# A change to a kernel

A Trainium2 kernel in raw Bass. Each change is traced through the code before it is run; then its result is given, and at the end why.

## The inputs

The reference program's inputs, by name, type and shape:

~~~text
L0_attn_x: float32 [8, 1024, 512]
L0_attn_Wd_q_w: float32 [512, 256]
L0_attn_Wd_q_b: float32 [256]
L0_attn_Wu_q_w: float32 [256, 512]
L0_attn_Wu_q_b: float32 [512]
L0_attn_Wq_r_w: float32 [256, 512]
L0_attn_Wq_r_b: float32 [512]
L0_attn_Wk_r_w: float32 [512, 512]
L0_attn_Wk_r_b: float32 [512]
L0_attn_Wd_kv_w: float32 [512, 256]
L0_attn_Wd_kv_b: float32 [256]
L0_attn_Wu_k_w: float32 [256, 512]
L0_attn_Wu_k_b: float32 [512]
L0_attn_Wu_v_w: float32 [256, 512]
L0_attn_Wu_v_b: float32 [512]
L0_attn_Wo_w: float32 [512, 512]
L0_attn_Wo_b: float32 [512]
L0_ffn_W_r: float32 [512, 512]
L0_ffn_W_k: float32 [512, 512]
L0_ffn_W_v: float32 [512, 512]
L0_ffn_mu_r: float32 [512]
L0_ffn_mu_k: float32 [512]
~~~

## The kernel

This version passes the check below. Parts that the changes do not touch are left out, as marked.

~~~python
import itertools
from contextlib import ExitStack
import concourse.bass as bass
from concourse import mybir
F32 = mybir.dt.float32
F32R = mybir.dt.float32r
ALU = mybir.AluOpType
ACT = mybir.ActivationFunctionType
AX = mybir.AxisListType.X
B, S, D, H = 8, 1024, 512, 16
DL = 256
HD = D // H
P = 128
FC = D // P
LC = DL // P
HG = P // HD
NG = B * FC
CH = 512
TPC = CH // P
CPB = S // CH
TR = 2
KT = S // P
# ... lines 23 to 25 left out
def is_first(c):
    return type(c) is int and c == 0
def fold_block(nc, sem, t, w, att, drams, x_v, x_in, x_loaded, ln):
    (wdq_d, wdkv_d, wuq_d, wqr_d, wuk_d, wuv_d, wkr_d, bdq_d, bdkv_d, buq_d, bqr_d, buk_d, bkr_d, buv_d,
     cos_d, sin_d, ident_d) = drams
    with ExitStack() as ctx:
        def sb(name, shape, dt=F32):
            return ctx.enter_context(nc.sbuf_tensor(name, shape, dt))
# ... lines 34 to 110 left out
                    m = nc.tensor.transpose(ps_t[:, f % TR, s * P:(s + 1) * P], x[:, s, f * P:(f + 1) * P], t["ident"][:])
# ... lines 112 to 168 left out
        def _(dve):
            def low(i, dst, src, hi):
                dve.wait_ge(hi_done, i + 1)
                nc.vector.tensor_tensor(dst, src, hi, ALU.subtract).then_inc(lo_done, 1)
# ... lines 173 to 178 left out
                nc.vector.tensor_tensor(w["k_lo"][:, c, 0:HD], ps_a[(FC + c) % 2][:, 0:HD], w["k_hi"][:, c, 0:HD], ALU.subtract)
                dve.wait_ge(k_sum, c + 1)
                nc.vector.tensor_tensor(w["k_lo"][:, c, HD:D], k_full[:, c % 2, HD:D], w["k_hi"][:, c, HD:D],
                                        ALU.subtract).then_inc(lo_done, 1)
# ... lines 183 to 239 left out
R3 = 3
NQ = S // CH
QT = CH // P
ROWS = 3 * HD
MR = 4
HALF_TILES = HG * QT
KCS = S // CH
def tiles(half, first, last):
    return [(half, j, kc) for j in range(first, last) for kc in range(KCS)]
USE = tiles(0, 0, HALF_TILES) + tiles(1, 0, 1) + [(0, HALF_TILES, 0)] + tiles(1, 1, HALF_TILES) + [(1, HALF_TILES, 0)]
USES = len(USE)
STEPS = USES
ROWS_AT = [USE.index((half, HALF_TILES, 0)) for half in range(2)]
# ... lines 253 to 262 stand in the diff
        for qc in range(NQ):
            sp.dma_start(att["q"][r][part * HD:(part + 1) * HD, qc, :, :].bitcast(F32),
                         src[n, :, qc * CH:(qc + 1) * CH].rearrange("(a p) t -> p a t", p=HD)).then_inc(att["loaded"][r], 16)
    for part, src in enumerate((kh_d, kh_d, kl_d)):
# ... lines 267 to 269 left out
def max_product(nc, pe, att, banks, ident, m, r, loads, u):
    half, j, kc = USE[u]
    bank = banks[BANK[u]]
# ... lines 273 to 276 left out
        nc.tensor.transpose(bank[0:HALF_TILES, 0:P], att["row_max"][:, half, :], ident[:]).then_inc(att["m_scored"], 1)
# ... lines 278 to 281 left out
    nc.tensor.matmul(bank[:, :], att["q"][r][0:ROWS, half, h, q * P:(q + 1) * P],
                     att["k"][r][0:ROWS, h, kc * CH:(kc + 1) * CH], start=True, stop=True).then_inc(att["m_scored"], 1)
def max_reduce(nc, dve, att, banks, m, u):
    half, j, kc = USE[u]
    bank = banks[BANK[u]]
# ... lines 287 to 295 stand in the diff
    if j == HALF_TILES - 1 and kc == KCS - 1:
        dve.wait_ge(att["m_read"], m * USES + u + 1)
        nc.vector.reduce_max(row_max[:, half, :], part_max[:, half, :, :], AX).then_inc(att["m_rows"], 1)
def stack_max(sp, held, att, n, r, half):
# ... lines 300 to 306 stand in the diff
    NI = len(ITEMS)
    STORED = 2 * FC
    PLAIN = STORED - 2
    RING = 4
# ... lines 311 to 314 left out
    with ExitStack() as ctx:
        def sb(name, shape, dt=F32):
            return ctx.enter_context(nc.sbuf_tensor(name, shape, dt))
# ... lines 318 to 333 left out
        ps_p = [ctx.enter_context(nc.psum_tensor(f"ps_p{i}", [P, CH], F32)) for i in range(RING)]
# ... lines 335 to 348 left out
        stored = [sem(f"stored{i}") for i in range(RING)]
# ... lines 350 to 353 left out
        def _(sp):
            def body(i, last):
# ... lines 356 to 361 left out
                for par in range(CPB):
# ... lines 363 to 367 left out
                    cs = slice(par * CH, (par + 1) * CH)
# ... lines 369 to 404 left out
                    m = nc.tensor.transpose(ps_t[f % TR][:, s * P:(s + 1) * P], x_in[par][:, s, f * P:(f + 1) * P], t["ident"][:])
# ... lines 406 to 505 left out
        def _(pool):
# ... lines 507 to 511 left out
            def body(i, last):
                for par in range(CPB):
                    c = i * CPB + par
                    cs = slice(par * CH, (par + 1) * CH)
# ... lines 516 to 533 left out
        def _(dve):
# ... lines 535 to 558 left out
            def low(c, n):
                kind, g = ITEMS[n]
                bias = t["bq"] if kind == "q" else t["bk"]
                dve.wait_ge(hi_done, c * STORED + n + 1)
                nc.vector.scalar_tensor_tensor(st_lo[:, n % RING, :], ps_p[n % RING][:, :], bias[:, g:g + 1],
                                               st_hi[:, n % RING, :], ALU.add, ALU.subtract).then_inc(lo_done, 1)
# ... lines 565 to 626 left out
            body(0, False)
# ... lines 628 to 634 stand in the diff
    UT = KB * HG
    TILES = UNITS * UT
    SR = 3
    PR = 3
    ADDS = ROUNDS + 1
# ... lines 640 to 645 left out
    def is_last(n):
        return type(n) is int and n == NG - 1
    def place(e):
        return e + (e >= L_AT) + (e >= L_AT + ROUNDS * UT)
    def l_place(n, qc):
        return RUN if is_last(n) and qc == NQ - 1 else L_AT + (qc + 1) * HALF_RUN
    def taken(n, v):
        if is_first(n):
            return v + (v < L_AT)
        return n * RUN + v
# ... lines 656 to 663 stand in the diff
        pairs = sb("pairs", [P, ROUNDS, HG, CH])
        o_sb = sb("o_sb", [P, NQ, CH])
        l_sb = sb("l_sb", [P, NQ, CH])
        ps_s = [ctx.enter_context(nc.psum_tensor(f"ps_s{i}", [P, CH], F32)) for i in range(SR)]
# ... lines 668 to 672 left out
        pv_done = sem("pv_done")
        pair_done = sem("pair_done")
# ... lines 675 to 682 stand in the diff
                step(n // R3, n % R3, n)
        @block.sync
        def _(sp):
            def store_o(n, qc):
                sp.wait_ge(o_out, n * NQ + qc + 1)
                sp.sem_inc(held, 1)
                sp.dma_start(o_d[n, :, qc * CH:(qc + 1) * CH], o_sb[:, qc, :]).then_inc(o_stored[qc], 16)
            def store_l(n, qc):
# ... lines 691 to 706 stand in the diff
                if not is_last(n):
                    stack_max(sp, held, att, n + 1, (r + 1) % R3, 1)
            load_group(sp, att, scratch, 1, 1)
            for r in range(1, R3):
                sp.dma_start(ks[r][ROWS:ROWS + 1, :, :].bitcast(F32),
                             ks[0][ROWS:ROWS + 1, :, :].bitcast(F32)).then_inc(rows_set, 16)
# ... lines 713 to 720 stand in the diff
        SPREAD_FIRST = [[0] * (UT + 1) if u < 2 else [2, 1, 1, 2, 1, 1, 2, 1, 0] for u in range(UNITS)]
        SPREAD_FIRST[UNITS - 1][UT] = 1
# ... lines 723 to 725 left out
        def _(pe):
# ... lines 727 to 751 left out
            def sums(n, qc):
# ... lines 753 to 802 left out
        def _(act):
            def take_o(n, qc):
                act.wait_ge(pv_done, n * UNITS + (qc + 1) * ROUNDS)
                if not is_first(n):
                    act.wait_ge(o_stored[qc], 16 * n)
                nc.scalar.copy(o_sb[:, qc, :], ps_o[:, :]).then_inc(o_out, 1)
            def take_l(n, qc):
                v = l_place(n, qc)
                act.wait_ge(sum_done, (n * NQ + qc + 1) * SUMS)
# ... lines 812 to 817 stand in the diff
                        take_o(n, 0)
                    if u == ROUNDS + 2:
                        take_l(n, 0)
                    if u == 1 and not is_first(n):
                        take_o(n - 1, 1)
                    if u == 2 and not is_first(n):
                        take_l(n - 1, 1)
                    if u >= PR or not is_first(n):
# ... lines 826 to 831 stand in the diff
                                             ACT.Exp, scale=SCALE).then_inc(exped, 1)
                if is_last(n):
# ... lines 834 to 837 left out
        def _(pool):
            def step(i, r, n):
                for u in range(UNITS):
# ... lines 841 to 860 left out
                    if w == 3:
                        pool.wait_ge(pair_done, h * ADDS + 4)
                        nc.gpsimd.tensor_tensor(pairs[:, 3, :, :], pairs[:, 2, :, :], pairs[:, 3, :, :],
                                                ALU.add).then_inc(pair_done, 1)
            rounds(step)
# ... lines 866 to 921 stand in the diff
        ln_step = sem("mix_ln_step")
# ... lines 923 to 925 left out
        xT_done = sem("xT_done")
        half_set = sem("mix_half_set")
# ... lines 928 to 933 stand in the diff
        xr_done = sem("xr_done")
        xrh_done = sem("xrh_done")
        xrl_done = sem("xrl_done")
# ... lines 937 to 942 left out
        gate_done = sem("gate_done")
        v_done = sem("mix_v_done")
        gated = sem("gated")
# ... lines 946 to 962 stand in the diff
            with eng.Fori(1, last_i) as i:
                body(i, False)
# ... lines 965 to 998 stand in the diff
                    c = i * CPB + par
# ... lines 1000 to 1014 stand in the diff
# ... lines 1015 to 1035 left out
                        m = nc.tensor.transpose(ps_t[f][:, s * P:(s + 1) * P], xn[:, s, f * P:(f + 1) * P], t["ident"][:])
                    m.then_inc(transposed, 1)
            def body(i, last):
                for par in range(CPB):
                    c = i * CPB + par
                    more = not (last and par == CPB - 1)
# ... lines 1042 to 1047 stand in the diff
                        else:
                            pe.wait_ge(gated, (c - 1) * TPC + g + 1)
                        gs = slice(g * P, (g + 1) * P)
# ... lines 1051 to 1056 stand in the diff
                    if more:
                        transposes(c + 1)
                    pe.wait_ge(kal_done, c * FC + FC)
                    for s in range(TPC):
                        pe.wait_ge(gate_done, c * TPC + s + 1)
                        by_token(s, ka_hi, ka_lo, "v").then_inc(v_done, 1)
# ... lines 1063 to 1075 stand in the diff
                    act.wait_ge(wo_done, c * TPC)
                nc.scalar.copy(o_hi[:], o_in[:]).then_inc(oh_done, 1)
            def x_T(c, par, batch):
                for f in range(FC):
                    act.wait_ge(transposed, c * FC + f + 1)
                    if f == 0 and (type(c) is not int or c >= 2):
# ... lines 1082 to 1088 stand in the diff
                    act.wait_ge(k_done, c * FC)
                nc.scalar.copy(xk_hi[:], mixed[:]).then_inc(xkh_done, 1)
                act.wait_ge(xr_done, c + 1)
                if not is_first(c):
                    act.wait_ge(r_done, c * TPC)
                nc.scalar.copy(xr_hi[:], diff[:]).then_inc(xrh_done, 1)
            def body(i, last):
                for par in range(CPB):
# ... lines 1097 to 1103 left out
                    for g in range(FC):
                        act.wait_ge(k_done, c * FC + g + 1)
                        if g >= RELU or not is_first(c):
                            act.wait_ge(kal_done, c * FC + g + 1 - RELU)
                        nc.scalar.activation(relu[:, g % RELU, :], ps_p[g][:, :], ACT.Relu).then_inc(relu_done, 1)
                        if g >= 1:
                            square_hi(g - 1)
                    square_hi(FC - 1)
# ... lines 1112 to 1131 stand in the diff
        def _(pool):
            nc.gpsimd.memset(xT[0][:, :, 0:1], 0.0).then_inc(zero_done, 1)
            nc.gpsimd.memset(minus_half[:], -0.5).then_inc(half_set, 1)
            pool.wait_ge(half_set, 1)
            pool.wait_ge(small_loaded, 16 * 3)
            def inv_std(c):
                pool.wait_ge(ln_step, c * 3 + 3)
                nc.gpsimd.tensor_tensor(rstd[:, :], rstd[:, :], minus_half[:, :], ALU.pow).then_inc(rstd_done, 1)
# ... lines 1140 to 1146 stand in the diff
            def add_bias(c, par, s):
                if s == 0:
                    pool.wait_ge(x_loaded, 16 * (c + 1))
                nc.gpsimd.tensor_tensor(xs[par][:, s, :], x_in[:, s, :], bo[:, :], ALU.add).then_inc(xb_done, 1)
# ... lines 1151 to 1156 left out
            def body(i, last):
                for par in range(CPB):
# ... lines 1159 to 1171 left out
                    if two_more:
                        o_low(c + 2)
                    if more:
# ... lines 1175 to 1190 stand in the diff
        @block.vector
        def _(dve):
# ... lines 1193 to 1199 stand in the diff
                    dve.wait_ge(xb_done, c * TPC + s + 1)
                    dve.wait_ge(wo_done, c * TPC + s + 1)
                    nc.vector.tensor_tensor(x[:, s, :], ps_p[s][:, :], x[:, s, :], ALU.add).then_inc(x1_done, 1)
# ... lines 1203 to 1220 left out
            def shift(c, par, batch, free_bank=lambda s: None):
                dve.wait_ge(xT_done, c * FC + FC)
                if par == 0:
                    dve.wait_ge(zero_done, 1)
                else:
                    dve.wait_ge(edge_done, batch + 1)
                cur, prev = xT[par][:, :, 1:CH + 1], xT[par][:, :, 0:CH]
                nc.vector.tensor_tensor(diff[:], cur, prev, ALU.subtract).then_inc(diff_done, 1)
                dve.wait_ge(diff_done, c + 1)
                for f in range(FC):
                    v = nc.vector.scalar_tensor_tensor(mixed[:, f, :], diff[:, f, :], mu_k[:, f:f + 1], prev[:, f, :],
                                                       ALU.mult, ALU.add)
                    if f == 1:
                        free_bank(0)
                v.then_inc(xk_done, 1)
                for f in range(FC):
                    if f in (0, 2):
                        free_bank(1 + f // 2)
                    v = nc.vector.scalar_tensor_tensor(diff[:, f, :], diff[:, f, :], mu_r[:, f:f + 1], prev[:, f, :],
# ... lines 1240 to 1245 stand in the diff
                dve.wait_ge(xrh_done, c + 1)
                nc.vector.tensor_tensor(xr_lo[:], diff[:], xr_hi[:], ALU.subtract).then_inc(xrl_done, 1)
            def body(i, last):
                for par in range(CPB):
                    c = i * CPB + par
                    more = not (last and par == CPB - 1)
                    def square_lo(g):
                        dve.wait_ge(kah_done, c * FC + g + 1)
                        nc.vector.tensor_tensor(ka_lo[:, g, :], relu[:, g % RELU, :], ka_hi[:, g, :],
                                                ALU.subtract).then_inc(kal_done, 1)
                    if more:
                        norm(c + 1, 1 - par)
                    for g in range(FC):
# ... lines 1259 to 1287 stand in the diff
    def scratch(name, shape, dt):
        return nc.dram_tensor(name, shape, dt, kind="Internal").ap()
    qk = [scratch(n, (B, FC, P, S), F32) for n in ("q_hi_scratch", "q_lo_scratch", "k_hi_scratch", "k_lo_scratch")]
    v_s = scratch("v_scratch", (B, FC, P, KT, P), F32)
# ... lines 1292 to 1312 stand in the diff
            "m_read": sem("m_read"),
# ... lines 1314 to 1320 stand in the diff
                return early.enter_context(nc.sbuf_tensor(name, shape, dt))
            t["cos"] = sb("cos", [2 * HD, S])
            t["sin"] = sb("sin", [2 * HD, S])
# ... lines 1324 to 1326 left out
            t["bv"] = sb("bv", [P, D])
            w = {k: sb("w_" + k, [P, FC, P if k == "rot" else D], F32R)
# ... lines 1329 to 1335 stand in the diff
                "rstd": sb("ln_rstd", [P, TPC]), "minus_half": sb("ln_minus_half", [P, TPC]),
                "turned": early.enter_context(nc.psum_tensor("ps_turned", [P, TR, CH], F32)),
                **{k: sem(k) for k in ("ln_step", "rstd_done", "normed", "transposed", "xhi_done", "xlo_done", "half_set")},
            }
# ... lines 1340 to 1348 stand in the diff
    from concourse.bass_utils import run_bass_kernel_spmd
# ... lines 1350 to 1382 left out
~~~

## The check

Each version is built for the chip and then run in the instruction-level simulator with its race detector on. The run must end, and the outputs must be finite and agree with the reference within bounds. A version can fail by a data race, a semaphore race, a deadlock, NaN or inf, wrong values, a read of memory that it has not written, or a refusal by the build. The simulator fills memory that was never written with NaN and refuses most reads of bytes that still belong to an earlier tile. The race detector takes semaphore waits and drains, with what follows from them, as order. Queue order serves between TensorE's matmuls and transposes, except in the row-tile case below; on another engine it does not order a compute instruction's write after an earlier compute instruction's read, whatever the distance. It also counts as data races, when nothing orders them, two engines on one PSUM bank and 32-partition quadrant, reads included; two matmuls from different row tiles of one tiling mode into one bank and quadrant; and two Pool instructions in which different Q7 cores both read or both write the same 16 partitions, the cores being counted from each operand's start partition. A wait on an engine's compute instruction covers its earlier compute instructions. Most reads of SBUF or PSUM bytes last written under another tensor's name are refused, padding included.

## Change 1, to the kernel above

~~~diff
--- before.py
+++ after.py
@@ -253,10 +253,56 @@
 BANK = [(sum(j < HALF_TILES for _, j, _ in USE[:u]) + (USE[u][1] == HALF_TILES)) % MR for u in range(USES)]
 EARLIER = [max(v for v in range(-USES, u) if BANK[v] == BANK[u]) for u in range(USES)]
 LOADS = 3 * NQ + 3
-def group_buffers(att, sb, r):
-    att["q"].append(sb(f"q_stack{r}", [ROWS + 1, NQ, HG, CH], F32R))
-    att["k"].append(sb(f"k_stack{r}", [ROWS + 1, HG, S], F32R))
-    att["v"].append(sb(f"v_tiles{r}", [P, KT, P]))
+def slot_buffers(sb, r):
+    return (sb(f"q_stack{r}", [P, 2, FC, D], F32R), sb(f"k_stack{r}", [P, 2, FC, D], F32R), sb(f"v_tiles{r}", [P, KT, P]))
+def group_views(att, slot):
+    q, k, v = slot
+    att["q"].append(q[0:ROWS + 1, :, :, :])
+    att["k"].append(k[0:ROWS + 1, :, :, :].rearrange("p n f d -> p (n f d)").rearrange("p (a t) -> p a t", a=HG))
+    att["v"].append(v)
+SC = H * S // P
+def mix_buffers0(sb):
+    return {"o_hi": sb("o_hi", [P, FC, CH], F32R), "o_lo": sb("o_lo", [P, FC, CH], F32R),
+            "w_o_lo": sb("mix_w_o_lo", [P, FC, D], F32R), "x_in": sb("mix_x_in", [P, TPC, D]),
+            "bo": sb("bo", [P, D]), "gate3": sb("gate3", [P, D])}
+def mix_buffers2(sb):
+    return {**{f"w_{k}": sb(f"mix_w_{k}", [P, FC, D], F32R) for k in ("o_hi", "k_lo", "r_lo", "k_hi")},
+            "relu": sb("relu", [P, 2, CH])}
+def raw_weights0(sb):
+    return [sb(f"raw_skip{i}", [P, FC, D]) for i in range(2)] + [sb("raw_o", [P, FC, D])]
+def raw_weights2(sb):
+    return [sb("early_inverse", [P, B - 1, SC]), sb("raw_skip2", [P, FC * D - (B - 1) * SC])] + [sb(f"raw_{k}", [P, FC, D]) for k in "kr"]
+def mix_start(buffers, raw, inverse, own, sem):
+    return {
+        **{k: buffers[k][:] for k in ("o_hi", "o_lo", "x_in", "bo", "gate3", "relu")},
+        "o_in": own("o_in", [P, FC, CH]),
+        "w_hi": {k: buffers[f"w_{k}_hi"][:] for k in "ok"},
+        "w_lo": {k: buffers[f"w_{k}_lo"][:] for k in "okr"},
+        "w_raw": {k: a[:] for k, a in zip("okr", raw)},
+        "sums": buffers["relu"][:].rearrange("p r t -> p (r t)")[:, 0:(B - 1) * SC].rearrange("p (b c) -> p b c", b=B - 1),
+        "inverse": inverse[:],
+        "mu_r": own("mu_r", [P, FC]), "mu_k": own("mu_k", [P, FC]),
+        "w_loaded": {k: sem(f"w_loaded_{k}") for k in "okrv"},
+        "small_loaded": sem("small_loaded"),
+        "x_loaded": sem("mix_x_loaded"), "o_loaded": sem("o_loaded"), "inv_loaded": sem("inv_loaded"),
+        "o_div": sem("o_div"), "oh_done": sem("oh_done"), "ol_done": sem("ol_done"),
+        "w_split_hi": sem("w_split_hi"), "w_split_lo": sem("w_split_lo"),
+        "l_loaded": sem("l_loaded"), "inv_done": sem("inv_done"), "inv_stored": sem("inv_stored"),
+        "o_stored": [sem(f"o_stored{q}") for q in range(NQ)],
+        "l_stored": [sem(f"l_stored{q}") for q in range(NQ)],
+    }
+def by_batch(a):
+    return a.rearrange("(b h) t -> b (h t)", b=B).rearrange("b (p c) -> p b c", p=P)
+def load_inverse(sp, mix, inv_d, dst, b, par):
+    cs = slice(par * CH, (par + 1) * CH)
+    inv_v = inv_d.rearrange("(b g a) t -> b g a t", g=FC, a=HG)
+    for a in range(HG):
+        sp.dma_start(dst[a * HD:(a + 1) * HD, :, :].bitcast(F32),
+                     inv_v[b, :, a, cs].rearrange("(o g) t -> o g t", o=1).broadcast_to([HD, FC, CH])
+                     ).then_inc(mix["inv_loaded"], 16)
+def load_heads(sp, mix, o_d, b, par):
+    o_v = o_d.rearrange("(b g) p t -> b p g t", g=FC)
+    sp.dma_start(mix["o_in"][:], o_v[b, :, :, par * CH:(par + 1) * CH]).then_inc(mix["o_loaded"], 16)
 def load_group(sp, att, scratch, n, r):
     qh_d, ql_d, kh_d, kl_d, v_d = scratch
     for part, src in enumerate((qh_d, ql_d, qh_d)):
@@ -287,9 +333,9 @@
     part_max, row_max, neg_max = att["part_max"], att["row_max"], att["neg_max"]
     dve.wait_ge(att["m_scored"], m * USES + u + 1)
     if j == HALF_TILES:
-        if not is_first(m):
-            dve.wait_ge(att["m_stacked"][half], 16 * m)
-        nc.vector.tensor_scalar(neg_max[:, half, :], bank[0:HALF_TILES, 0:P], -1.0, None,
+        if half == 1 or not is_first(m):
+            dve.wait_ge(att["m_stacked"][1 - half], 16 * (m + half))
+        nc.vector.tensor_scalar(neg_max[:, :], bank[0:HALF_TILES, 0:P], -1.0, None,
                                 ALU.mult).then_inc(att["m_read"], 1)
         return
     nc.vector.reduce_max(part_max[:, half, j, kc:kc + 1], bank[:, :], AX).then_inc(att["m_read"], 1)
@@ -300,7 +346,7 @@
     sp.wait_ge(att["m_read"], n * USES + ROWS_AT[half] + 1)
     sp.sem_inc(held, 1)
     sp.dma_start(att["q"][r][ROWS:ROWS + 1, half, :, :].bitcast(F32).rearrange("o a t -> o (a t)"),
-                 att["neg_max"][:, half, :].bitcast(F32)).then_inc(att["m_stacked"][half], 16)
+                 att["neg_max"][:, :].bitcast(F32)).then_inc(att["m_stacked"][half], 16)
 def project_block(nc, sem, held, t, w, x_v, x_in, x_loaded, ln, att, grouped, scratch):
     qh_d, ql_d, kh_d, kl_d, v_d = scratch
     ITEMS = [("q", 1), ("q", 2), ("q", 3), ("k", 1), ("k", 2), ("k", 3), ("q", 0), ("k", 0)] + [("v", s) for s in range(TPC)]
@@ -628,7 +674,7 @@
             with dve.Fori(1, last_i) as i:
                 body(i, False)
             body(last_i, True)
-def attend_block(nc, sem, held, t, att, scratch, o_d, l_d):
+def attend_block(nc, sem, held, t, att, scratch, o_d, l_s, inv_d, slot2, mix, x_v, wo_d, wr_d, wk_d, bo_d, mur_d, muk_d):
     KB = 2
     ROUNDS = KT // KB
     UNITS = NQ * ROUNDS
@@ -656,8 +702,9 @@
     with ExitStack() as ctx:
         def sb(name, shape, dt=F32):
             return ctx.enter_context(nc.sbuf_tensor(name, shape, dt))
-        for r in range(1, R3):
-            group_buffers(att, sb, r)
+        l_d = l_s.rearrange("(n a) t -> n a t", a=HG)
+        group_views(att, slot_buffers(sb, 1))
+        group_views(att, slot2)
         qs, ks, vt, ones = att["q"], att["k"], att["v"], att["ones"]
         loaded, v_loaded, m_scored, m_read, m_stacked = (att[k] for k in ("loaded", "v_loaded", "m_scored", "m_read", "m_stacked"))
         probs = sb("probs", [P, PR, KB, HG, CH])
@@ -675,8 +722,7 @@
         joined = sem("joined")
         sum_done = sem("sum_done")
         o_out = sem("o_out")
-        o_stored = [sem(f"o_stored{q}") for q in range(NQ)]
-        l_stored = [sem(f"l_stored{q}") for q in range(NQ)]
+        o_stored, l_stored = mix["o_stored"], mix["l_stored"]
         block = ctx.enter_context(nc.Block())
         def rounds(step):
             for n in range(NG):
@@ -691,16 +737,43 @@
                 sp.wait_ge(exped, taken(n, l_place(n, qc)))
                 sp.sem_inc(held, 1)
                 sp.dma_start(l_d[n, :, qc * CH:(qc + 1) * CH], l_sb[0:P - HD + 1:HD, qc, :]).then_inc(l_stored[qc], 16)
+            def load_weight(k, src):
+                sp.dma_start(mix["w_raw"][k], src.rearrange("(c p) n -> p c n", p=P)).then_inc(mix["w_loaded"][k], 16)
+            def weights_of_the_mix():
+                for q in range(NQ):
+                    sp.wait_ge(l_stored[q], 16 * FC * (B - 1))
+                sp.dma_start(mix["sums"], by_batch(l_s)[:, 0:B - 1, :]).then_inc(mix["l_loaded"], 16)
+                for k, src in (("k", wk_d), ("r", wr_d)):
+                    load_weight(k, src)
+                sp.dma_start(mix["mu_r"][:], mur_d).then_inc(mix["small_loaded"], 16)
+                sp.dma_start(mix["mu_k"][:], muk_d).then_inc(mix["small_loaded"], 16)
+            def first_chunk_of_the_mix():
+                load_weight("o", wo_d)
+                for q in range(NQ):
+                    sp.wait_ge(o_stored[q], 16 * FC)
+                load_heads(sp, mix, o_d, 0, 0)
+                sp.dma_start(mix["bo"], bo_d.rearrange("(a n) -> a n", a=1).broadcast_to([P, D])).then_inc(mix["small_loaded"], 16)
+                sp.dma_start(mix["x_in"], x_v[0, 0]).then_inc(mix["x_loaded"], 16)
+            def first_inverse_of_the_mix():
+                sp.wait_ge(mix["inv_done"], 1)
+                sp.dma_start(by_batch(inv_d)[:, 0:B - 1, :], mix["inverse"]).then_inc(mix["inv_stored"], 16)
+                sp.wait_ge(mix["inv_stored"], 16)
+                load_inverse(sp, mix, inv_d, mix["o_lo"], 0, 0)
             def step(i, r, n):
-                if not (type(n) is int and n + 2 >= NG):
-                    if not is_first(n):
-                        sp.wait_ge(pv_done, n * UNITS)
-                        sp.sem_inc(held, 1)
+                if not is_first(n):
+                    sp.wait_ge(pv_done, n * UNITS)
+                if n + 2 < NG:
                     load_group(sp, att, scratch, n + 2, (r + 2) % R3)
+                elif n + 2 == NG:
+                    weights_of_the_mix()
+                else:
+                    first_chunk_of_the_mix()
                 if not is_first(n):
                     store_o(n - 1, 1)
                     store_l(n - 1, 1)
-                if not is_last(n):
+                if is_last(n):
+                    first_inverse_of_the_mix()
+                else:
                     stack_max(sp, held, att, n + 1, (r + 1) % R3, 0)
                 store_o(n, 0)
                 store_l(n, 0)
@@ -713,8 +786,6 @@
             rounds(step)
             store_o(NG - 1, 1)
             store_l(NG - 1, 1)
-            for s in o_stored + l_stored:
-                sp.wait_ge(s, 16 * NG)
         SPREAD = [[1] * UT + [0] for _ in range(UNITS)]
         SPREAD[ROUNDS][2] = 2
         SPREAD[UNITS - 1][UT] = 1
@@ -812,6 +883,9 @@
                 if not is_first(n):
                     act.wait_ge(l_stored[qc], 16 * n)
                 nc.scalar.copy(l_sb[:, qc, :], ps_s[v % SR][:, :]).then_inc(exped, 1)
+            def weight_high(k):
+                act.wait_ge(mix["w_loaded"][k], 16)
+                nc.scalar.copy(mix["w_hi"][k], mix["w_raw"][k]).then_inc(mix["w_split_hi"], 1)
             def step(i, r, n):
                 for u in range(UNITS):
                     if u == ROUNDS + 1:
@@ -826,6 +900,14 @@
                         act.wait_ge(pv_done, n * UNITS + u - PR + 1)
                         qc, w = divmod(u - PR, ROUNDS)
                         act.wait_ge(pair_done, (n * NQ + qc) * ADDS + w + 1)
+                    if is_last(n) and u == ROUNDS - 1:
+                        weight_high("o")
+                    if is_last(n) and u == ROUNDS:
+                        act.wait_ge(mix["inv_stored"], 16)
+                        weight_high("k")
+                    if is_last(n) and u == UNITS - 1:
+                        act.wait_ge(mix["o_div"], 1)
+                        nc.scalar.copy(mix["o_hi"], mix["o_in"][:]).then_inc(mix["oh_done"], 1)
                     for x in range(UT):
                         act.wait_ge(scored, n * TILES + u * UT + x + 1)
                         nc.scalar.activation(probs[:, (r * UNITS + u) % PR, x // HG, x % HG, :], ps_s[place(u * UT + x) % SR][:, :],
@@ -866,56 +948,57 @@
         @block.vector
         def _(dve):
             def step(i, r, n):
+                def weight_low(k, split):
+                    dve.wait_ge(mix["w_split_hi"], split)
+                    nc.vector.tensor_tensor(mix["w_lo"][k], mix["w_raw"][k], mix["w_hi"][k], ALU.subtract).then_inc(mix["w_split_lo"], 1)
                 if not is_last(n):
                     for u in range(USES):
                         max_reduce(nc, dve, att, ps_m, n + 1, u)
+                    return
+                dve.wait_ge(mix["l_loaded"], 16)
+                nc.vector.reciprocal(mix["inverse"], mix["sums"]).then_inc(mix["inv_done"], 1)
+                dve.wait_ge(mix["o_loaded"], 16)
+                dve.wait_ge(mix["inv_loaded"], 16 * HG)
+                nc.vector.tensor_tensor(mix["o_in"][:], mix["o_in"][:], mix["o_lo"].bitcast(F32), ALU.mult).then_inc(mix["o_div"], 1)
+                weight_low("o", 1)
+                weight_low("k", 2)
+                dve.wait_ge(mix["oh_done"], 1)
+                nc.vector.tensor_tensor(mix["o_lo"], mix["o_in"][:], mix["o_hi"], ALU.subtract).then_inc(mix["ol_done"], 1)
             rounds(step)
-def mix_block(nc, sem, held, t, x_d, o_d, l_d, inv_d, wo_d, wr_d, wk_d, wv_d, bo_d, mur_d, muk_d, out_d):
+def mix_block(nc, sem, held, t, mix, x_v, o_d, l_d, inv_d, wv_d, out_d):
     RELU = 2
     with ExitStack() as ctx:
         def sb(name, shape, dt=F32):
             return ctx.enter_context(nc.sbuf_tensor(name, shape, dt))
-        w_hi = {k: sb(f"mix_w_{k}_hi", [P, FC, D], F32R) for k in "okrv"}
-        w_lo = {k: sb(f"mix_w_{k}_lo", [P, FC, D], F32R) for k in "okrv"}
-        bo = sb("bo", [P, D])
-        mu_r = sb("mu_r", [P, FC])
-        mu_k = sb("mu_k", [P, FC])
-        x_in = sb("mix_x_in", [P, TPC, D])
+        w_hi = {**mix["w_hi"], **{k: sb(f"mix_w_{k}_hi", [P, FC, D], F32R)[:] for k in "rv"}}
+        w_lo = {**mix["w_lo"], "v": sb("mix_w_v_lo", [P, FC, D], F32R)[:]}
+        bo, mu_r, mu_k, x_in = mix["bo"], mix["mu_r"], mix["mu_k"], mix["x_in"]
         xs = [sb(f"xs{i}", [P, TPC, D]) for i in range(2)]
-        o_in = sb("o_in", [P, FC, CH])
-        o_hi = sb("o_hi", [P, FC, CH], F32R)
-        o_lo = sb("o_lo", [P, FC, CH], F32R)
+        o_in, o_hi, o_lo = mix["o_in"], mix["o_hi"], mix["o_lo"]
         xT = [sb(f"xT{i}", [P, FC, CH + 1]) for i in range(2)]
         diff = sb("diff", [P, FC, CH])
         mixed = sb("mixed", [P, FC, CH])
-        xn = mixed[:].rearrange("p f t -> p (f t)").rearrange("p (s d) -> p s d", s=TPC)
+        relu = mix["relu"]
+        w_raw = {**mix["w_raw"], "v": diff[:]}
+        xn = mixed
         xk_hi = sb("xk_hi", [P, FC, CH], F32R)
         xk_lo = sb("xk_lo", [P, FC, CH], F32R)
         xr_hi = sb("xr_hi", [P, FC, CH], F32R)
         xr_lo = sb("xr_lo", [P, FC, CH], F32R)
-        relu = sb("relu", [P, RELU, CH])
         ka_hi = sb("ka_hi", [P, FC, CH], F32R)
         ka_lo = sb("ka_lo", [P, FC, CH], F32R)
-        gate = sb("gate", [P, TPC, D])
+        gate_most = sb("gate", [P, TPC - 1, D])
+        gate = [gate_most[:, s, :] for s in range(TPC - 1)] + [mix["gate3"]]
         stats = sb("mix_stats", [P, TPC, 6])
         mv = sb("mix_mv", [P, TPC, 2])
         rstd = sb("mix_rstd", [P, TPC])
         minus_half = sb("mix_minus_half", [P, TPC])
         ps_t = [ctx.enter_context(nc.psum_tensor(f"mix_t{i}", [P, CH], F32)) for i in range(FC)]
         ps_p = [ctx.enter_context(nc.psum_tensor(f"mix_p{i}", [P, CH], F32)) for i in range(TPC)]
-        w_loaded = {k: sem(f"w_loaded_{k}") for k in "okrv"}
-        small_loaded = sem("small_loaded")
-        w_split_hi = sem("w_split_hi")
-        w_split_lo = sem("w_split_lo")
-        l_loaded = sem("l_loaded")
-        inv_done = sem("inv_done")
-        inv_stored = sem("inv_stored")
-        x_loaded = sem("mix_x_loaded")
-        o_loaded = sem("mix_o_loaded")
-        inv_loaded = sem("inv_loaded")
-        o_div = sem("o_div")
-        oh_done = sem("oh_done")
-        ol_done = sem("ol_done")
+        w_loaded, small_loaded, w_split_hi, w_split_lo = (mix[k] for k in ("w_loaded", "small_loaded", "w_split_hi", "w_split_lo"))
+        l_loaded, inv_done, inv_stored = (mix[k] for k in ("l_loaded", "inv_done", "inv_stored"))
+        x_loaded, o_loaded, inv_loaded = (mix[k] for k in ("x_loaded", "o_loaded", "inv_loaded"))
+        o_div, oh_done, ol_done = (mix[k] for k in ("o_div", "oh_done", "ol_done"))
         xb_done = sem("xb_done")
         wo_done = sem("wo_done")
         x1_done = sem("x1_done")
@@ -928,6 +1011,10 @@
         zero_done = sem("zero_done")
         edge_done = sem("edge_done")
         diff_done = sem("diff_done")
+        first_diff = sem("first_diff")
+        first_mixed = sem("first_mixed")
+        first_hi = sem("first_hi")
+        first_lo = sem("first_lo")
         xk_done = sem("xk_done")
         xkh_done = sem("xkh_done")
         xkl_done = sem("xkl_done")
@@ -946,17 +1033,11 @@
         out_done = sem("out_done")
         out_stored = sem("out_stored")
         block = ctx.enter_context(nc.Block())
-        x_v = x_d.rearrange("b (h s p) d -> b h p s d", h=CPB, p=P)
         out_v = out_d.rearrange("b (h s p) d -> b h p s d", h=CPB, p=P)
-        o_v = o_d.rearrange("(b g) p t -> b p g t", g=FC)
         ORDER = "okrv"
-        staging = {"o": x_in, "k": xs[1], "r": diff, "v": mixed}
-        SC = H * S // P
-        sums = gate[:].rearrange("p s d -> p (s d)")[:, 0:B * SC].rearrange("p (b c) -> p b c", b=B)
-        inv = relu[:].rearrange("p r t -> p (r t)")[:, 0:B * SC].rearrange("p (b c) -> p b c", b=B)
-        def by_batch(a):
-            return a.rearrange("(b h) t -> b (h t)", b=B).rearrange("b (p c) -> p b c", p=P)
-        inv_v = inv_d.rearrange("(b g a) t -> b g a t", g=FC, a=HG)
+        sums, inv = (gate[s][:, 0:SC].rearrange("p (b c) -> p b c", b=1) for s in range(2))
+        first_inverse = ka_lo
+        first_mix = xT[1][:, :, 1:CH + 1]
         last_i = B - 1
         def chunks(eng, body):
             body(0, False)
@@ -965,34 +1046,16 @@
             body(last_i, True)
         @block.sync
         def _(sp):
-            def load_o(b, par, o_too=True):
-                cs = slice(par * CH, (par + 1) * CH)
-                if o_too:
-                    sp.dma_start(o_in[:], o_v[b, :, :, cs]).then_inc(o_loaded, 16)
-                for a in range(HG):
-                    sp.dma_start(o_lo[a * HD:(a + 1) * HD, :, :].bitcast(F32),
-                                 inv_v[b, :, a, cs].rearrange("(o g) t -> o g t", o=1).broadcast_to([HD, FC, CH])
-                                 ).then_inc(inv_loaded, 16)
-            sp.dma_start(sums, by_batch(l_d)).then_inc(l_loaded, 16)
-            sp.dma_start(o_in[:], o_v[0, :, :, 0:CH]).then_inc(o_loaded, 16)
-            sp.wait_ge(inv_done, 1)
-            sp.dma_start(by_batch(inv_d)[:, 0:1, :], inv[:, 0:1, :]).then_inc(inv_stored, 16)
-            for k, src in zip(ORDER, (wo_d, wk_d, wr_d, wv_d)):
-                sp.dma_start(staging[k][:], src.rearrange("(c p) n -> p c n", p=P)).then_inc(w_loaded[k], 16)
-                if k == "o":
-                    sp.wait_ge(inv_stored, 16)
-                    load_o(0, 0, o_too=False)
-                    sp.dma_start(bo[:], bo_d.rearrange("(a n) -> a n", a=1).broadcast_to([P, D])).then_inc(small_loaded, 16)
-                    sp.dma_start(mu_r[:], mur_d).then_inc(small_loaded, 16)
-                    sp.dma_start(mu_k[:], muk_d).then_inc(small_loaded, 16)
-                    sp.wait_ge(w_split_lo, 1)
-                    sp.dma_start(x_in[:], x_v[0, 0]).then_inc(x_loaded, 16)
-            sp.wait_ge(wo_done, TPC)
-            load_o(0, 1)
+            load_heads(sp, mix, o_d, 0, 1)
+            load_inverse(sp, mix, inv_d, first_inverse, 0, 1)
+            sp.dma_start(diff[:], wv_d.rearrange("(c p) n -> p c n", p=P)).then_inc(w_loaded["v"], 16)
+            for stored in mix["l_stored"] + mix["o_stored"]:
+                sp.wait_ge(stored, 16 * NG)
+            sp.dma_start(sums, by_batch(l_d)[:, B - 1:B, :]).then_inc(l_loaded, 16)
             sp.wait_ge(xb_done, TPC)
             sp.dma_start(x_in[:], x_v[0, 1]).then_inc(x_loaded, 16)
             sp.wait_ge(inv_done, 2)
-            sp.dma_start(by_batch(inv_d)[:, 1:B, :], inv[:, 1:B, :]).then_inc(inv_stored, 16)
+            sp.dma_start(by_batch(inv_d)[:, B - 1:B, :], inv).then_inc(inv_stored, 16)
             sp.wait_ge(inv_stored, 32)
             def body(i, last):
                 for par in range(CPB):
@@ -1000,15 +1063,17 @@
                     if not last:
                         sp.wait_ge(wo_done, c * TPC + 2 * TPC)
                         sp.sem_inc(held, 1)
-                        load_o(i + 1, par)
+                        load_heads(sp, mix, o_d, i + 1, par)
+                        load_inverse(sp, mix, inv_d, o_lo, i + 1, par)
                         sp.wait_ge(xb_done, c * TPC + 2 * TPC)
                         sp.sem_inc(held, 1)
                         sp.dma_start(x_in[:], x_v[i + 1, par]).then_inc(x_loaded, 16)
                     sp.wait_ge(out_done, c * TPC + TPC)
                     sp.sem_inc(held, 1)
-                    sp.dma_start(out_v[i, par], gate[:]).then_inc(out_stored, 16)
+                    sp.dma_start(out_v[i, par, :, 0:TPC - 1, :], gate_most[:]).then_inc(out_stored, 16)
+                    sp.dma_start(out_v[i, par, :, TPC - 1, :], gate[TPC - 1]).then_inc(out_stored, 16)
             chunks(sp, body)
-            sp.wait_ge(out_stored, 16 * B * CPB)
+            sp.wait_ge(out_stored, 32 * B * CPB)
         @block.tensor
         def _(pe):
             def product(out, stat_hi, stat_lo, mov_hi, mov_lo):
@@ -1042,6 +1107,8 @@
                     if more:
                         project(c + 1)
                     pe.wait_ge(xkl_done, c + 1)
+                    if is_first(c):
+                        pe.wait_ge(w_split_lo, 2)
                     for g in range(FC):
                         if more:
                             pe.wait_ge(x1_done, (c + 1) * TPC + g + 1)
@@ -1051,6 +1118,8 @@
                         product(ps_p[g][:, :], lambda f: w_hi["k"][:, f, gs], lambda f: w_lo["k"][:, f, gs],
                                 lambda f: xk_hi[:, f, :], lambda f: xk_lo[:, f, :]).then_inc(k_done, 1)
                     pe.wait_ge(xrl_done, c + 1)
+                    if is_first(c):
+                        pe.wait_ge(w_split_lo, len(ORDER))
                     for s in range(TPC):
                         pe.wait_ge(relu_done, c * TPC + s + 1)
                         by_token(s, xr_hi, xr_lo, "r").then_inc(r_done, 1)
@@ -1063,13 +1132,12 @@
             pe.wait_ge(w_split_lo, 1)
             project(0)
             transposes(0)
-            pe.wait_ge(w_split_lo, len(ORDER))
             chunks(pe, body)
         @block.scalar
         def _(act):
             def weights_high(k):
                 act.wait_ge(w_loaded[k], 16)
-                nc.scalar.copy(w_hi[k][:], staging[k][:]).then_inc(w_split_hi, 1)
+                nc.scalar.copy(w_hi[k], w_raw[k]).then_inc(w_split_hi, 1)
             def o_high(c):
                 act.wait_ge(o_div, c + 1)
                 if not is_first(c):
@@ -1082,7 +1150,15 @@
                         act.wait_ge(xr_done, c - 1)
                         if par == 0:
                             act.wait_ge(edge_done, batch)
+                    elif f == 0 and c == 1:
+                        act.wait_ge(xkl_done, 1)
                     nc.scalar.copy(xT[par][:, f, 1:CH + 1], ps_t[f][:, :]).then_inc(xT_done, 1)
+            def first_highs():
+                for f in range(FC):
+                    act.wait_ge(*((xk_done, 1) if f == FC - 1 else (first_mixed, f + 1)))
+                    nc.scalar.copy(xk_hi[:, f, :], first_mix[:, f, :]).then_inc(xkh_done if f == FC - 1 else first_hi, 1)
+                act.wait_ge(xr_done, 1)
+                nc.scalar.copy(xr_hi[:], diff[:]).then_inc(xrh_done, 1)
             def highs(c):
                 act.wait_ge(xk_done, c + 1)
                 if not is_first(c):
@@ -1112,20 +1188,18 @@
                     for s in range(TPC):
                         act.wait_ge(r_done, c * TPC + s + 1)
                         if s == 0 and not is_first(c):
-                            act.wait_ge(out_stored, 16 * c)
-                        nc.scalar.activation(gate[:, s, :], ps_p[s][:, :], ACT.Sigmoid).then_inc(gate_done, 1)
+                            act.wait_ge(out_stored, 32 * c)
+                        nc.scalar.activation(gate[s], ps_p[s][:, :], ACT.Sigmoid).then_inc(gate_done, 1)
                     if more:
                         x_T(c + 1, 1 - par, i + par)
                         if not (last and par == CPB - 2):
                             o_high(c + 2)
                         highs(c + 1)
-            weights_high("o")
-            o_high(0)
-            for k in ORDER[1:]:
+            for k in ORDER[2:]:
                 weights_high(k)
+            o_high(1)
             x_T(0, 0, 0)
-            o_high(1)
-            highs(0)
+            first_highs()
             act.wait_ge(inv_stored, 32)
             chunks(act, body)
         @block.gpsimd
@@ -1140,7 +1214,8 @@
             def divide(c):
                 pool.wait_ge(o_loaded, 16 * (c + 1))
                 pool.wait_ge(inv_loaded, 16 * HG * (c + 1))
-                nc.gpsimd.tensor_tensor(o_in[:], o_in[:], o_lo[:].bitcast(F32), ALU.mult).then_inc(o_div, 1)
+                inverse = first_inverse[:] if type(c) is int and c == 1 else o_lo
+                nc.gpsimd.tensor_tensor(o_in[:], o_in[:], inverse.bitcast(F32), ALU.mult).then_inc(o_div, 1)
             def o_low(c):
                 pool.wait_ge(oh_done, c + 1)
                 nc.gpsimd.tensor_tensor(o_lo[:], o_in[:], o_hi[:], ALU.subtract).then_inc(ol_done, 1)
@@ -1175,16 +1250,16 @@
                         pool.wait_ge(xr_done, c + 2)
                     for s in range(TPC):
                         pool.wait_ge(gated, c * TPC + s + 1)
-                        nc.gpsimd.tensor_tensor(gate[:, s, :], gate[:, s, :], xs[par][:, s, :], ALU.add).then_inc(out_done, 1)
+                        nc.gpsimd.tensor_tensor(gate[s], gate[s], xs[par][:, s, :], ALU.add).then_inc(out_done, 1)
                         if two_more:
                             pool.wait_ge(out_done, c * TPC + s + 1)
                             add_bias(c + 2, par, s)
             for s in range(TPC):
                 add_bias(0, 0, s)
+            divide(1)
             inv_std(0)
+            o_low(1)
             edge(0)
-            divide(1)
-            o_low(1)
             for s in range(TPC):
                 add_bias(1, 1, s)
             chunks(pool, body)
@@ -1193,7 +1268,7 @@
             def weights_low(n):
                 k = ORDER[n]
                 dve.wait_ge(w_split_hi, n + 1)
-                nc.vector.tensor_tensor(w_lo[k][:], staging[k][:], w_hi[k][:], ALU.subtract).then_inc(w_split_lo, 1)
+                nc.vector.tensor_tensor(w_lo[k], w_raw[k], w_hi[k], ALU.subtract).then_inc(w_split_lo, 1)
             def norm(c, par):
                 x = xs[par]
                 for s in range(TPC):
@@ -1240,6 +1315,29 @@
                                                        ALU.mult, ALU.add)
                 v.then_inc(xr_done, 1)
                 free_bank(3)
+            def first_shift():
+                def low(f):
+                    dve.wait_ge(*((xkh_done, 1) if f == FC - 1 else (first_hi, f + 1)))
+                    nc.vector.tensor_tensor(xk_lo[:, f, :], first_mix[:, f, :], xk_hi[:, f, :],
+                                            ALU.subtract).then_inc(xkl_done if f == FC - 1 else first_lo, 1)
+                dve.wait_ge(zero_done, 1)
+                for f in range(FC):
+                    dve.wait_ge(xT_done, f + 1)
+                    cur, prev = xT[0][:, f, 1:CH + 1], xT[0][:, f, 0:CH]
+                    nc.vector.tensor_tensor(diff[:, f, :], cur, prev, ALU.subtract).then_inc(diff_done if f == FC - 1 else first_diff, 1)
+                    dve.wait_ge(*((diff_done, 1) if f == FC - 1 else (first_diff, f + 1)))
+                    nc.vector.scalar_tensor_tensor(first_mix[:, f, :], diff[:, f, :], mu_k[:, f:f + 1], prev,
+                                                   ALU.mult, ALU.add).then_inc(xk_done if f == FC - 1 else first_mixed, 1)
+                    if f >= 1:
+                        low(f - 1)
+                low(FC - 1)
+                for f in range(FC):
+                    v = nc.vector.scalar_tensor_tensor(diff[:, f, :], diff[:, f, :], mu_r[:, f:f + 1], xT[0][:, f, 0:CH],
+                                                       ALU.mult, ALU.add)
+                v.then_inc(xr_done, 1)
+            def first_shift_low():
+                dve.wait_ge(xrh_done, 1)
+                nc.vector.tensor_tensor(xr_lo[:], diff[:], xr_hi[:], ALU.subtract).then_inc(xrl_done, 1)
             def shift_low(c):
                 dve.wait_ge(xkh_done, c + 1)
                 nc.vector.tensor_tensor(xk_lo[:], mixed[:], xk_hi[:], ALU.subtract).then_inc(xkl_done, 1)
@@ -1259,29 +1357,21 @@
                         square_lo(g)
                     def gated_value(s):
                         dve.wait_ge(v_done, c * TPC + s + 1)
-                        nc.vector.tensor_tensor(gate[:, s, :], ps_p[s][:, :], gate[:, s, :], ALU.mult).then_inc(gated, 1)
+                        nc.vector.tensor_tensor(gate[s], ps_p[s][:, :], gate[s], ALU.mult).then_inc(gated, 1)
                     if more:
                         shift(c + 1, 1 - par, i if par == 0 else i + 1, gated_value)
                         shift_low(c + 1)
                     else:
                         for s in range(TPC):
                             gated_value(s)
-            dve.wait_ge(l_loaded, 16)
-            nc.vector.reciprocal(inv[:, 0:1, :], sums[:, 0:1, :]).then_inc(inv_done, 1)
-            weights_low(0)
-            dve.wait_ge(o_loaded, 16)
-            dve.wait_ge(inv_loaded, 16 * HG)
-            nc.vector.tensor_tensor(o_in[:], o_in[:], o_lo[:].bitcast(F32), ALU.mult).then_inc(o_div, 1)
-            dve.wait_ge(oh_done, 1)
-            nc.vector.tensor_tensor(o_lo[:], o_in[:], o_hi[:], ALU.subtract).then_inc(ol_done, 1)
+            weights_low(2)
+            dve.wait_ge(l_loaded, 32)
+            nc.vector.reciprocal(inv, sums).then_inc(inv_done, 1)
             dve.wait_ge(small_loaded, 16 * 3)
-            dve.sem_inc(held, 1)
-            for n in range(1, len(ORDER)):
-                weights_low(n)
             norm(0, 0)
-            nc.vector.reciprocal(inv[:, 1:B, :], sums[:, 1:B, :]).then_inc(inv_done, 1)
-            shift(0, 0, 0)
-            shift_low(0)
+            weights_low(3)
+            first_shift()
+            first_shift_low()
             chunks(dve, body)
 def block_program(nc, x, wdqT, bdq, wuq, buq, wqr, bqr, wkr, bkr, wdkvT, bdkv, wuk, buk, wuv, buv, wo, bo,
                   wrT, wkT, wvT, mu_r, mu_k, cos, sin, ident, out):
@@ -1292,21 +1382,27 @@
     o_s = scratch("o_scratch", (NG, P, S), F32)
     l_s = scratch("l_scratch", (NG * HG, S), F32)
     inv_s = scratch("inv_scratch", (NG * HG, S), F32)
+    x_v = x.rearrange("b (h s p) d -> b h p s d", h=CPB, p=P)
     with ExitStack() as ctx:
         def sem(name):
             return ctx.enter_context(nc.semaphore(name))
         held = sem("held")
-        t = {"ident": ctx.enter_context(nc.sbuf_tensor("ident", [P, P], F32))}
-        kept = ExitStack()
-        def keep(name, shape, dt=F32):
-            return kept.enter_context(nc.sbuf_tensor(name, shape, dt))
+        def lasting(name, shape, dt=F32):
+            return ctx.enter_context(nc.sbuf_tensor(name, shape, dt))
+        t = {"ident": lasting("ident", [P, P])}
+        def overlaid(buffers, *which):
+            with ExitStack() as passing:
+                return buffers(lambda name, shape, dt=F32: passing.enter_context(nc.sbuf_tensor(name, shape, dt)), *which)
+        slot0 = overlaid(slot_buffers, 0)
+        raw0 = overlaid(raw_weights0)
+        mix0 = mix_buffers0(lasting)
         att = {
             "q": [], "k": [], "v": [],
-            "ones": keep("ones", [P, HD]),
+            "ones": lasting("ones", [P, HD]),
             "ones_done": sem("ones_done"),
-            "part_max": keep("part_max", [P, 2, HG * QT, KCS]),
-            "row_max": keep("row_max", [P, 2, HG * QT]),
-            "neg_max": keep("neg_max", [HG * QT, 2, P], F32R),
+            "part_max": lasting("part_max", [P, 2, HG * QT, KCS]),
+            "row_max": lasting("row_max", [P, 2, HG * QT]),
+            "neg_max": lasting("neg_max", [HG * QT, P], F32R),
             "loaded": [sem(f"stack_loaded{r}") for r in range(R3)],
             "v_loaded": [sem(f"vt_loaded{r}") for r in range(R3)],
             "m_scored": sem("m_scored"),
@@ -1314,7 +1410,7 @@
             "m_rows": sem("m_rows"),
             "m_stacked": [sem(f"m_stacked{h}") for h in range(2)],
         }
-        group_buffers(att, keep, 0)
+        group_views(att, slot0)
         grouped = [d.rearrange("b g p t -> (b g) p t") for d in qk] + [v_s.rearrange("b g p k d -> (b g) p k d")]
         with ExitStack() as early:
             def sb(name, shape, dt=F32):
@@ -1329,7 +1425,6 @@
                  for k in ("q_hi", "q_lo", "k_hi", "k_lo", "v_hi", "v_lo", "rot")}
             x_in = [sb(f"x_in{i}", [P, TPC, D]) for i in range(CPB)]
             x_loaded = [sem(f"x_loaded{i}") for i in range(CPB)]
-            x_v = x.rearrange("b (h s p) d -> b h p s d", h=CPB, p=P)
             ln = {
                 "xT_hi": [sb("xT_hi0", [P, FC, CH], F32R)], "xT_lo": [sb("xT_lo0", [P, FC, CH], F32R)],
                 "stats": sb("ln_stats", [P, TPC, 6]), "mv": sb("ln_mv", [P, TPC, 2]),
@@ -1340,9 +1435,12 @@
             fold_block(nc, sem, t, w, att, (wdqT, wdkvT, wuq, wqr, wuk, wuv, wkr, bdq, bdkv, buq, bqr, buk, bkr, buv,
                                        cos, sin, ident), x_v, x_in, x_loaded, ln)
             project_block(nc, sem, held, t, w, x_v, x_in, x_loaded, ln, att, grouped, (*qk, v_s))
-        attend_block(nc, sem, held, t, att, grouped, o_s, l_s.rearrange("(n a) t -> n a t", a=HG))
-        kept.close()
-        mix_block(nc, sem, held, t, x, o_s, l_s, inv_s, wo, wrT, wkT, wvT, bo, mu_r, mu_k, out)
+        slot2 = overlaid(slot_buffers, 2)
+        raw2 = overlaid(raw_weights2)
+        mix = mix_start({**mix0, **mix_buffers2(lasting)}, raw0[2:] + raw2[2:], raw2[0], lasting, sem)
+        attend_block(nc, sem, held, t, att, grouped, o_s, l_s, inv_s, slot2, mix, x_v,
+                     wo, wrT, wkT, bo, mu_r, mu_k)
+        mix_block(nc, sem, held, t, mix, x_v, o_s, l_s, inv_s, wvT, out)
 def kernel(**inputs):
     import numpy as np
     import concourse.bacc as bacc
~~~

### Trace

1. Hunks in order.
- Helpers: `slot_buffers`, `group_views`, `mix_buffers0/2`, `raw_weights0/2` and `mix_start` overlay mix tensors on attention slots 0 and 2.
- `max_reduce`/`stack_max`: `neg_max` becomes one `[16, P]` buffer, with waits on `m_stacked[1 - half]`.
- `attend_block` setup: slots 1 and 2 become views; `o_stored`/`l_stored` come from `mix`.
- Attend SP: the mix weights wk and wr load at n=30, wo, the first chunk and first inverse at n=31; the final stored waits leave.
- Attend ACT: `weight_high("o")` at u=3, `weight_high("k")` at u=4, the `o_hi` copy at u=7.
- Attend DVE, last step: reciprocal, division, the low parts of o and k.
- `mix_block`: tensors from `mix`; `gate` splits into three rows plus `gate3`; `first_*` semaphores; SP loads an inverse into `ka_lo`; `out_stored` counts 32 per chunk; PE gains `w_split_lo` waits; ACT gains `first_highs`; Pool's `divide(1)` reads `ka_lo`; DVE gains `first_shift`.
- `block_program`: `lasting`, `overlaid`, order of allocation.

2. Layout of a slot: q is 2·4·512·4 = 16384 bytes, k 16384, v 8·128·4 = 4096; together 36864. Slot 0 under `mix_buffers0`: `o_hi` 0–8192, `o_lo` to 16384, `w_o_lo` to 24576, `x_in` to 32768, `bo` to 34816, `gate3` to 36864. `raw_weights0` skips 16384, so `raw_o` lies exactly on `w_o_lo`. The split `w_lo = w_raw - w_hi` is then elementwise in place, each operand read under the name that wrote it.

3. Slot 2: SC = 16·1024/128 = 128. `early_inverse` is 7·128·4 = 3584 bytes at 0–3584, `raw_skip2` is 4608 to 8192, `raw_k` runs to 16384 and `raw_r` to 24576. The order `("o_hi", "k_lo", "r_lo", "k_hi")` gives `w_o_hi` 0–8192, `w_k_lo` to 16384, `w_r_lo` to 24576, `w_k_hi` to 32768, `relu` to 36864. So `early_inverse` shares bytes with `w_o_hi`, not with `w_k_hi`. This is kept for step 7. `sums`, 3584 bytes in `relu`, stays clear of the rest.

4. Space in the mix block. Lasting: 512 + 36864 + (128+256+128+512) + 36864 + 8192 + 64 = 83520, the small ones padded to 32. Mix: three weights 24576, xs 16384, xT 2·8224 = 16448, diff and mixed 16384, xk and xr 32768, ka 16384, gate 6144, statistics 192: 129280. The sum is 212800, against 208 KiB = 212992, so it fits by 192 bytes if that is the exact limit. Attend: 3·36864 + 1536 + 8192 + 64 + 49152 + 32768 + 8192 = 210496, which fits too.

5. Are the slots free when overlaid? NG = 32; n=29 uses slot 2, n=30 slot 0, n=31 slot 1. At n=30 SP has `sp.wait_ge(pv_done, n * UNITS)` = 240, so group 29 is finished before slot 2 is filled. At n=31 the wait is 248, and slot 0 is free. The sums need 28 stores per half: `16 * FC * (B - 1)` = 448. By step 30, stores 0 to 28 have been issued, and `act.wait_ge(l_stored[qc], 16 * n)` keeps two from being in flight together. The sums' load is sound.

6. Does one `neg_max` buffer lose a row or deadlock? For m=1, half 0 waits `m_stacked[1]` ≥ 16 and half 1 waits `m_stacked[0]` ≥ 32, each the store that read the previous contents. SP issues half 0 of n+1 before `store_o(n, 0)`, and it needs only `m_read` up to `ROWS_AT[0]`. There is no cycle for m ≥ 1. Where project issues the stacks for m=0 is left out.

7. Who orders the bytes 0–3584 of slot 2 in the last round? DVE writes them: `nc.vector.reciprocal(mix["inverse"], mix["sums"]).then_inc(mix["inv_done"], 1)`. SP's DMA reads them after `sp.wait_ge(mix["inv_done"], 1)`, into `inv_d`, raising `inv_stored`. ACT writes them in `nc.scalar.copy(mix["w_hi"][k], mix["w_raw"][k])` with k = "o", at u = ROUNDS - 1 = 3. Its waits are `pv_done` ≥ 249, `pair_done`, and in `weight_high` only `w_loaded["o"]` ≥ 16. The wait `act.wait_ge(mix["inv_stored"], 16)` stands one unit later, at u = 4, before "k", whose output lies at 24576–32768.

8. Could another chain carry the order? `w_loaded["o"]` comes from a DMA that SP issues in `first_chunk_of_the_mix`, before `first_inverse_of_the_mix`, so it says nothing of the later DMA. `pv_done` and `scored` belong to PE attention work; DVE's last signal into that work is the `m_read`/`m_rows` of group 31, before the reciprocal. Printed Pool additions in `pair_done` do not touch the inverse. ACT's take at u=2 releases `store_l(30, 1)`, after which SP issues the inverse DMA; that puts the DMA's issue after an earlier ACT instruction, not its completion before the u=3 copy. DMA issue and completion are separate: the Trainium skill's DMA page names the completion semaphore as the only ordering an author has. So the copy is unordered both with the DMA's read and with the reciprocal's write.

9. Would luck with timing hide it? The DMA may well land during the eight activations of u=2, leaving values right, but the detector judges by waits. No wait lies between, so the pair counts as a data race on any schedule.

10. Rest of attend. `o_lo` receives the inverse after `inv_stored` ≥ 16; DVE multiplies after `o_loaded` and all four `inv_loaded` parts; ACT copies `o_hi` after `o_div`; DVE rewrites `o_lo` after `oh_done`, which follows `o_div`. `weight_low("o", 1)` and `("k", 2)` match ACT's order. No cycle: SP's inverse needs DVE's reciprocal and the stores queued before it, which ACT's takes at u=1 and u=2 release; DVE then needs SP's loads and ACT's copies at u=3, 4 and 7, none of which waits for anything that DVE does later.

11. Mix block, buffer `diff`. `wv` is loaded there; ACT reads it, then DVE's `weights_low(3)` reads it. Next DVE runs `first_shift`, which writes `diff[:, 0, :]` after `zero_done` and `xT_done` ≥ 1. Does either cover the earlier read? `xT_done` comes through ACT and PE from the normed chunk 0, which precedes `weights_low(3)`; the wait of PE is only `w_split_lo` ≥ 1. Nothing waits on increment 4 before that write. A write after an earlier read on VectorE is not ordered by the queue in this check, so this is a second race, met later.

12. Other mix places. `divide(1)` reads `first_inverse` = `ka_lo`, whose first other writer, `square_lo(0)` of chunk 0, follows long chains. The output uses two DMAs of 16, and `32 * c` and `32 * B * CPB` agree. `inv_done` ≥ 2 and `inv_stored` ≥ 32 match one further increment of each.

13. Weighing: the overlap of `early_inverse` and `w_o_hi` is met first, in round 31 of attention, and no wait orders it. The `diff` reuse comes afterwards and is of the same kind. Space is close but adds up. The forecast is a data race, ACT's write of the high part of `wo` against the store of the first reciprocals.

Verdict before the run: it fails with a data race (chance of passing: 4 in 100).

### Result

The version failed with a data race.

~~~text
RaceCondition: Single-core race (core 0)
WRITE(mix_w_o_hi) without proper synchronization with prior op READ(early_inverse) that updates inv_stored to 16, but this WRITE only waited on inv_stored >= 0. The prior op is SDMA packets on HWDGE queue of SP (qSPDynamicHW) engines 0,1,2,3,4,5,6,7,8,9,10,11,12,13,14,15 (#872 on engine 0).
Prior Instruction I-4071 :  SP DMACopy wait:S[inv_done]>=1 out=[dt.float32@inv_scratch_set:[[128, 128], [16384, 7], [1, 128]]] in=[dt.float32@early_inverse_set:[[896, 128], [128, 7], [1, 128]]] queue=qSPDynamicHW mode=Copy oob_is_err=True cce_op=AluOpType.bypass single_packet=False ant_dge_precooked=True  update:S[inv_stored]+=16
Current Instruction I-20436 : ACT TensorCopy wait:S[w_loaded_o]>=16 out=[dt.float32r@mix_w_o_hi_set:[[2048, 128], [1, 2048]]] in=[dt.float32@raw_o_set:[[2048, 128], [1, 2048]]]  update:S[w_split_hi]++1
~~~

## Trying a fix

Step 7 found it: the ACT write I-20436 of `mix_w_o_hi` waits only for `w_loaded_o`, while DMA I-4071 may still read `early_inverse`; `inv_stored` reaches 16 unobserved. The wait belongs before "o". Two further overlaps need repair: `diff`, of step 11, and `ka_lo` over `o_sb` and `l_sb`, unlocked by the moved stored waits.

~~~diff
--- before.py
+++ after.py
@@ -902,7 +902,7 @@
                         act.wait_ge(pair_done, (n * NQ + qc) * ADDS + w + 1)
                     if is_last(n) and u == ROUNDS - 1:
+                        act.wait_ge(mix["inv_stored"], 16)
                         weight_high("o")
                     if is_last(n) and u == ROUNDS:
-                        act.wait_ge(mix["inv_stored"], 16)
                         weight_high("k")
                     if is_last(n) and u == UNITS - 1:
@@ -1048,8 +1048,8 @@
         def _(sp):
             load_heads(sp, mix, o_d, 0, 1)
-            load_inverse(sp, mix, inv_d, first_inverse, 0, 1)
             sp.dma_start(diff[:], wv_d.rearrange("(c p) n -> p c n", p=P)).then_inc(w_loaded["v"], 16)
             for stored in mix["l_stored"] + mix["o_stored"]:
                 sp.wait_ge(stored, 16 * NG)
+            load_inverse(sp, mix, inv_d, first_inverse, 0, 1)
             sp.dma_start(sums, by_batch(l_d)[:, B - 1:B, :]).then_inc(l_loaded, 16)
             sp.wait_ge(xb_done, TPC)
@@ -1371,4 +1371,5 @@
             norm(0, 0)
             weights_low(3)
+            dve.wait_ge(w_split_lo, len(ORDER))
             first_shift()
             first_shift_low()
~~~

`inv_stored` at 16 follows both the reciprocal and its store, so it orders the copy; SP reaches that store after ACT's units 1 and 2, so unit 3 may wait without a cycle. `ka_lo` at 198272 to 206464 is filled only after the stores from `o_sb`, which starts at 202304, and `l_sb`. `w_split_lo` at 4 closes `diff`. No space or total changes. The remaining risk lies in left-out mix lines and the reordered Pool start. Chance of passing: 77 in 100.

The patched version passed the check.

The pass confirms that `early_inverse` is stored before `weight_high("o")`; the patched version was not run on a chip. The patch cures the reported race. No run tested the hunks for `ka_lo` and `diff` alone, though the addresses and waits support both. It gives up loading the second inverse before the last stores finish; the load of wv still stands ahead of those waits, and the loads after them stood there already.

## Why change 1 failed

The deciding rule is in the Trainium skill's DMA page: only the full completion count shows that a DMA is done. Before the change the reciprocals and the high part of wo had separate tensors, `relu` and `mix_w_o_hi`. For `ka_lo` the rule is that nothing orders DMAs across engines; the waits at the end of attention protected it. For `diff`, VectorE's queue does not, in this check, order a write after an earlier read.

A chip is exposed too: a late store would send bytes of the wo high part as reciprocals. How often the timing would allow that was not run.

The trace in hindsight. The forecast before the run was right. Step 7 decided it, and step 8 shut the other chains. Step 12 is incomplete: "whose first other writer, `square_lo(0)` of chunk 0, follows long chains" holds but looks only forward, and no step asks what the load into `ka_lo` overwrites. In the attend block `o_sb` starts 36864 + 49152 + 32768 = 118784 bytes above the lasting buffers and `l_sb` ends at 126976; `ka_lo` spans 114752–122944 from the same base, so it covers all of `o_sb` and the first 64 bytes of `l_sb`. In the failing version SP's load into `ka_lo` precedes the waits on the last stores, so it can overwrite both while they are read. The patched version puts those waits first. Step 11's second race, on `diff`, is closed there by `dve.wait_ge(w_split_lo, len(ORDER))`. Neither was reported by the failing run, which stopped earlier. The pass bears out that the layout of step 4 fits.

To carry over. When buffers of a later phase are overlaid on bytes still in use, list for each new write the DMAs and engines that last read or wrote those bytes under any name, and find the waits, direct or through other engines, that put their completion before that write. When a phase's final store waits are moved, add up addresses for every load or other write that now precedes them.
